# A transformer block with gated recurrent attention and routed experts

A Trainium2 kernel in Tile, and a series of changes to it. Each change is traced through the code, then its result is given.

The kernel takes 2048 tokens in blocks of 256 and splits each block's work into small named steps such as `k`, `vsum` and `scan`. Matrix products and transposes run on PE into PSUM banks, ACT and DVE evacuate them, ACT makes squares and activations, DVE does the head sums, scaling and the recurrent scan, and Pool and the DMA queues do side work. Block 0's steps and the earlier steps of blocks 1 and 2 follow the hand-written list `opening`, where `behind(DVE, POOL, ACT, PE)` holds each step's instructions behind the last one traced earlier on the same engine. The remaining steps are sorted by `places`, together with the perceptron, routing and shared-expert work. Data dependencies and tile slots are tracked automatically, so a tile of a tag whose `bufs` slots are all held waits until an earlier tile's readers have finished.

## The kernel

This version passes the check below. Parts that the changes do not touch are left out, as marked.

~~~python
from contextlib import ExitStack
from itertools import cycle
import concourse.bass as bass
import concourse.tile as tile
from concourse import mybir
from concourse.masks import make_identity, make_upper_triangular
from concourse._compat import with_exitstack
F32 = mybir.dt.float32
U32 = mybir.dt.uint32
I32 = mybir.dt.int32
AF = mybir.ActivationFunctionType
ALU = mybir.AluOpType
AX = mybir.AxisListType
SP, PE = mybir.EngineType.SP, mybir.EngineType.PE
DVE, POOL = mybir.EngineType.DVE, mybir.EngineType.Pool
ACT = mybir.EngineType.Activation
P = 128
EPS = 1e-5
L2_EPS = 1e-12
TB = 256
TOPK = 2
@with_exitstack
def kernel_body(ctx: ExitStack, tc: tile.TileContext, a: dict, out: bass.AP):
# ... lines 24 to 26 left out
    T, C = x.shape
    H = a["Wg"].shape[1]
    D = C // H
    KC = C // P
    KCONV = a["conv_w"].shape[2]
    HALO = KCONV - 1
    FF = a["Wgate"].shape[1]
    NF = FF // P
    E, _, I = a["w_gate"].shape
    SI = a["sw_gate"].shape[1]
    GU = 2 * I
    WE = KC * GU + 2 * C
    NS = SI // P
    TAIL = SI - NS * P
    NT = TB // P
    NB = T // TB
    NH = NT * H
    NP = NT * TOPK
    assert T % TB == 0 and NT == 2 and KC == 2 and P < I <= 2 * P and TAIL == 64 and E == 8
    ES = T + P
    NR = T * TOPK // P + E - 1
    ROWS = E * ES + E * P
    const = ctx.enter_context(tc.tile_pool(name="const", bufs=1))
    wpool = ctx.enter_context(tc.tile_pool(name="weights", bufs=1))
    act = ctx.enter_context(tc.tile_pool(name="act", bufs=1))
    attention = ExitStack()
    att = attention.enter_context(
        tc.tile_pool(name="attention", bufs=1, side="right", reuse_waits="tile")
    )
    small = ctx.enter_context(tc.tile_pool(name="small", bufs=2))
    ps = ctx.enter_context(tc.tile_pool(name="ps", bufs=2, space=bass.MemoryType.PSUM))
    BANKS = {"A": 2, "B": 1, "M": 3, "S": 1, "D": 1}
    def psum(part):
        return ps.tile([P, 512], F32, tag=part, name=f"ps{part}", bufs=BANKS[part])
    ident = const.tile([P, P], F32, name="ident")
    make_identity(nc, ident)
    ones = const.tile([P, P], F32, name="ones")
    nc.gpsimd.memset(ones, 1.0)
    neg_half = const.tile([P, NT], F32, name="neg_half")
    nc.gpsimd.memset(neg_half, -0.5)
    earlier = const.tile([P, P], F32, name="earlier")
    make_upper_triangular(nc, earlier, diag=False)
    W = C + 2
    zeros = const.tile([P, W], F32, name="zeros")
    nc.gpsimd.memset(zeros, 0.0)
    nc.gpsimd.memset(zeros[:, C : C + 1], float(T * TOPK))
    first_pair_i = const.tile([P, NB * NT], I32, name="first_pair_i")
    nc.gpsimd.iota(first_pair_i, [[P * TOPK, NB * NT]], base=0, channel_multiplier=TOPK)
    first_pair = const.tile([P, NB * NT], F32, name="first_pair")
    count_i = const.tile([P, NR], I32, name="count_i")
    nc.gpsimd.iota(count_i, [[1, NR]], base=0, channel_multiplier=0)
    count = const.tile([P, NR], F32, name="count")
    experts_iota = count[:, 0:E]
    first_rows = const.tile([P, E], F32, name="first_rows")
    block_rows = const.tile([P, NR], F32, name="block_rows")
    xs = tc.dram_tile([ROWS, W], F32, name="xs")
    ys = tc.dram_tile([T * TOPK, C], F32, name="ys")
    def behind(*engines):
        traced, held = nc.cur_bb.bb.instructions, ExitStack()
        for engine in engines:
            last = next((i for i in reversed(traced) if i.engine == engine), None)
            if last is not None:
                held.enter_context(tc.issue_after(last))
        return held
    def in_tokens(ap, b):
        return ap[b * TB : (b + 1) * TB, :].rearrange("(n p) c -> p n c", p=P)
    x_tiles = {}
    def load_x(b):
        x_tiles[b] = act.tile([P, NT, C], F32, tag="x", name=f"x_{b}", bufs=NB)
        nc.sync.dma_start(x_tiles[b], in_tokens(x, b))
    def in_rows(ap):
        return ap.rearrange("(k p) n -> p k n", p=P)
    first, gate_names = ("ln1w", "ln1b", "conv_b"), ("big", "bog")
    out_names = ("ln2w", "ln2b", "gnw", "gnb")
    setup = [act.tile([P, NT, C], F32, tag="h1", name=f"setup{i}", bufs=3) for i in range(3)]
    in_rows_, gate_rows = setup[0][0 : len(first), 0, :], setup[0][0 : len(gate_names), 1, :]
    bg_row, out_rows = setup[1][0:1, 0, :], setup[1][0 : len(out_names), 1, :]
    r_rows = setup[2][0 : E + 1, 0, :]
    warm = const.tile([P, NT], F32, name="warm")
    nc.vector.memset(warm, 0.0)
    nc.scalar.activation(warm, warm, AF.Silu)
    load_x(0)
    loads = ExitStack()
    loads.enter_context(behind(ACT))
    for r, nm in enumerate(first):
        nc.scalar.dma_start(in_rows_[r : r + 1, :], a[nm].unsqueeze(0))
    conv_w = const.tile([P, KC, KCONV], F32, name="conv_w")
    nc.scalar.dma_start(conv_w, a["conv_w"].rearrange("(k p) o j -> p k (o j)", p=P))
    w_qk = att.tile([P, KC, 2 * C], F32, name="w_qk")
    nc.sync.dma_start(w_qk[:, :, C:], in_rows(a["Wk"]))
    w_v = att.tile([P, KC, C], F32, name="w_v")
    nc.sync.dma_start(w_v, in_rows(a["Wv"]))
    w_io = att.tile([P, KC, 2 * C], F32, name="w_io")
    nc.sync.dma_start(w_io[:, :, 0:C], in_rows(a["Wig"]))
    head_rows = {nm: const.tile([P, D], F32, name=nm) for nm in ("vnw", "vnb", "mnw", "mnb")}
    for r, nm in enumerate(gate_names):
        nc.scalar.dma_start(gate_rows[r : r + 1, :], a[nm].unsqueeze(0))
    bg_raw = const.tile([1, H], F32, name="bg_raw")
    nc.scalar.dma_start(bg_raw, a["bg"].unsqueeze(0))
    loads.close()
    load_x(1)
    w_g_raw = const.tile([P, KC, H], F32, name="w_g_raw")
    nc.sync.dma_start(w_g_raw, in_rows(a["Wg"]))
    for nm in ("vnw", "vnb"):
        nc.sync.dma_start(head_rows[nm], a[nm].partition_broadcast(P))
    nc.sync.dma_start(w_qk[:, :, 0:C], in_rows(a["Wq"]))
    nc.sync.dma_start(w_io[:, :, C:], in_rows(a["Wog"]))
    def load_out_rows():
        for r, nm in enumerate(out_names):
            nc.gpsimd.dma_start(out_rows[r : r + 1, :], a[nm].unsqueeze(0))
    def load_rows():
        for nm in ("mnw", "mnb"):
            nc.gpsimd.dma_start(head_rows[nm], a[nm].partition_broadcast(P))
        nc.gpsimd.dma_start(r_rows[0:E, :], a["router_w"])
        nc.gpsimd.dma_start(r_rows[E : E + 1, :], a["shared_gate_w"].unsqueeze(0))
    w_o = att.tile([P, KC, C], F32, name="w_o")
    nc.sync.dma_start(w_o, in_rows(a["Wo"]))
    load_x(2)
    w_gate = wpool.tile([P, KC, FF], F32, name="w_gate")
    nc.sync.dma_start(w_gate, in_rows(a["Wgate"]))
    w_val = wpool.tile([P, KC, FF], F32, name="w_val")
    nc.sync.dma_start(w_val, in_rows(a["Wval"]))
    w_out = wpool.tile([P, NF, C], F32, name="w_out")
    nc.sync.dma_start(w_out, in_rows(a["Wout"]))
    for b in range(3, NB):
        load_x(b)
    s_gu = wpool.tile([P, KC, (2 * NS + 1) * P], F32, name="s_gu")
# ... lines 154 to 160 left out
    s_down = wpool.tile([P, NS + 1, C], F32, name="s_down")
    nc.sync.dma_start(s_down[:, 0:NS, :], in_rows(a["sw_down"][0 : NS * P, :]))
    nc.sync.dma_start(s_down[0:TAIL, NS, :], a["sw_down"][NS * P :, :])
    cols_a = const.tile([P, KC, len(first)], F32, name="cols_a")
    cols_b = const.tile([P, KC, len(gate_names) + 1], F32, name="cols_b")
    cols_c = const.tile([P, KC, len(out_names)], F32, name="cols_c")
    w_r = const.tile([P, KC, E + 1], F32, name="w_r")
    def to_columns(*groups):
        for src, dst in groups:
            n = src.shape[0]
            pt = psum("S")
            for k in range(KC):
                nc.tensor.transpose(
                    pt[:, k * 16 : k * 16 + n], src[:, k * P : (k + 1) * P], ident[:n, :n]
                )
            nc.vector.tensor_copy(
                dst, pt[:, 0 : KC * 16].rearrange("p (k n) -> p k n", k=KC)[:, :, 0:n]
            )
    (ln1w, ln1b, conv_b), (big_h, bog_h, bg_h), (ln2w, ln2b, gnw, gnb) = (
        [[cols[:, k, r : r + 1] for k in range(KC)] for r in range(cols.shape[2])]
        for cols in (cols_a, cols_b, cols_c)
    )
    BY_PE = (1, 2)
    diagonal = [act.tile([P, KCONV, P], F32, tag="f", name=f"diagonal{k}", bufs=NB) for k in range(KC)]
    def diagonals():
        for k in range(KC):
            for j in range(KCONV):
                nc.gpsimd.tensor_scalar(diagonal[k][:, j, :], ident, conv_w[:, k, j : j + 1], None, ALU.mult)
    w_g = att.tile([P, KC, C], F32, name="w_g")
    wv_sum = const.tile([P, KC * H], F32, name="wv_sum")
    wv_heads = w_v.rearrange("p k (h d) -> p (k h) d", d=D)
    def center_weights():
        nc.vector.tensor_reduce(wv_sum, wv_heads, AX.X, ALU.add)
        nc.vector.scalar_tensor_tensor(
            wv_heads, wv_sum.unsqueeze(2).to_broadcast([P, KC * H, D]), -1.0 / D, wv_heads,
            ALU.mult, ALU.add,
        )
    def spread_decay():
        nc.vector.tensor_copy(
            w_g.rearrange("p k (h r) -> p k h r", r=D),
            w_g_raw.unsqueeze(3).to_broadcast([P, KC, H, D]),
        )
    def vector_columns():
        to_columns((in_rows_, cols_a))
    def gate_columns():
        nc.vector.tensor_copy(
            bg_row.rearrange("o (h r) -> o h r", r=D), bg_raw.unsqueeze(2).to_broadcast([1, H, D])
        )
        to_columns((gate_rows, cols_b[:, :, 0:2]), (bg_row, cols_b[:, :, 2:]))
        nc.vector.tensor_scalar(cols_b, cols_b, 0.5, None, ALU.mult)
    def way_out_columns():
        to_columns((out_rows, cols_c))
        nc.vector.tensor_scalar(cols_c[:, :, 3:], cols_c[:, :, 3:], 0.5, None, ALU.mult)
        nc.vector.tensor_scalar(cols_c[:, :, 2:3], cols_c[:, :, 2:3], 2.0, None, ALU.mult)
    def tables_ready():
        to_columns((r_rows, w_r))
        nc.vector.tensor_copy(count, count_i)
        nc.vector.tensor_scalar(first_rows, experts_iota, float(ES), None, ALU.mult)
        nc.vector.tensor_scalar(block_rows, count, float(P), None, ALU.mult)
        nc.gpsimd.tensor_copy(first_pair, first_pair_i)
        nc.gpsimd.memset(seen, 0.0)
        nc.gpsimd.memset(s_down[TAIL:, NS, :], 0.0)
        nc.gpsimd.memset(shid[TAIL:, NS, :], 0.0)
    def rsqrt(part, y, t):
        w = small.tile(list(t.shape), F32, tag=f"rw{part}{t.shape[1]}", name="rw")
        nc.vector.tensor_scalar(
            y.bitcast(I32), t.bitcast(I32), -0.5, float(0x5F1FFFF9), ALU.mult, ALU.add
        )
        for by, less in ((-0.703952253, 1.68191391), (-0.50000016, 1.50000048)):
            nc.vector.tensor_tensor(w, y, y, ALU.mult)
            nc.vector.scalar_tensor_tensor(w, w, by, t, ALU.mult, ALU.mult)
            nc.vector.scalar_tensor_tensor(y, w, less, y, ALU.add, ALU.mult)
    def stats(part, src):
        nt = src.shape[1]
        st = small.tile([P, nt, 6], F32, tag=f"st{part}", name="ln_st")
        mv = small.tile([P, nt, 2], F32, tag=f"mv{part}", name="ln_mv", bufs=4)
        for n in range(nt):
            nc.vector.bn_stats(st[:, n, :], src[:, n, :])
            nc.vector.bn_aggr(mv[:, n, :], st[:, n, :])
        return mv
    def scale_of(part, src):
        mv = stats(part, src)
        nt = src.shape[1]
        rs = small.tile([P, nt], F32, tag=f"rs{part}", name="ln_rs")
        nc.gpsimd.tensor_scalar(rs, mv[:, :, 1], EPS, None, ALU.add)
        nc.gpsimd.tensor_tensor(rs, rs, neg_half[:, 0:nt], ALU.pow)
        return mv, rs
    def normalize(part, dst, src, mv, rs):
        nt = src.shape[1]
        nb = small.tile([P, nt], F32, tag=f"nb{part}", name="ln_nb")
        nc.vector.scalar_tensor_tensor(nb, mv[:, :, 0], -1.0, rs, ALU.mult, ALU.mult)
        for n in range(nt):
            nc.scalar.activation(
                dst[:, n, :], src[:, n, :], AF.Identity, bias=nb[:, n : n + 1],
                scale=rs[:, n : n + 1],
            )
    def heads(t):
        return t.rearrange("p n (h d) -> p (n h) d", d=D)
    def per_head(s):
        return s.unsqueeze(2).to_broadcast([P, NH, D])
    def over_heads(row):
        return row.unsqueeze(1).to_broadcast([P, NH, D])
    def center(dst, src):
        total = small.tile([P, NH], F32, tag="hn_sum", name="hn_sum")
        nc.vector.tensor_reduce(total, heads(src), AX.X, ALU.add)
        nc.vector.scalar_tensor_tensor(
            heads(dst), per_head(total), -1.0 / D, heads(src), ALU.mult, ALU.add
        )
    SQ = {"A": 3, "B": 2}
    def squares(part, t):
        sq = att.tile([P, NT, C], F32, tag=f"sq{part}", name="sq", bufs=SQ[part])
        nc.scalar.activation(sq, t, AF.Square)
        return sq
    def head_sums(dst, t):
        nc.vector.tensor_reduce(dst, heads(t), AX.X, ALU.add)
    def to_channels(part, src):
        pt = psum(part)
        for k in range(KC):
            for n in range(NT):
                nc.tensor.transpose(
                    pt[:, k * TB + n * P : k * TB + (n + 1) * P], src[:, n, k * P : (k + 1) * P],
                    ident,
                )
        return pt.rearrange("p (k t) -> p k t", k=KC)
    def product(po, lhs, rhs):
        for i in range(len(lhs)):
            nc.tensor.matmul(po, lhs[i], rhs[i], start=(i == 0), stop=(i == len(lhs) - 1))
    def tok(n):
        return slice(n * P, (n + 1) * P)
    live = [{} for _ in range(NB)]
    seen = const.tile([P, 2, E], F32, name="seen")
    shid = act.tile([P, NS + 1, TB], F32, name="shid")
    halo, last = [None], [None]
    def enter(b):
        t, xt = live[b], x_tiles[b]
        def enter_stats():
            mv = stats("L", xt)
            inner = small.tile([P, NT], F32, tag="inner", name=f"inner_{b}", bufs=3)
            va = small.tile([P, NT], F32, tag="va", name=f"va_{b}", bufs=3)
            nc.gpsimd.tensor_scalar(va, mv[:, :, 1], 1.0 + EPS, EPS * EPS, ALU.mult, ALU.add)
            nc.gpsimd.tensor_tensor(inner, va, neg_half, ALU.pow)
            t.update(mv=mv, inner=inner, va=va)
        def enter_back():
            mv, inner, va = t["mv"], t["inner"], t["va"]
            outer = small.tile([P, NT], F32, tag="outer", name=f"outer_{b}")
            nc.gpsimd.tensor_scalar(outer, mv[:, :, 1], EPS, None, ALU.add)
            nc.gpsimd.tensor_tensor(outer, outer, neg_half, ALU.pow)
            back = small.tile([P, NT], F32, tag="back", name=f"back_{b}", bufs=5)
            nc.gpsimd.tensor_tensor(back, va, inner, ALU.mult)
            nc.gpsimd.tensor_tensor(back, back, outer, ALU.mult)
            t.update(back=back)
        def enter_norm():
            ln = att.tile([P, NT, C], F32, tag="ln1", name=f"ln1_{b}", bufs=4)
            normalize("L", ln, xt, t["mv"], t["inner"])
            t.update(ln=ln)
        return enter_stats, enter_back, enter_norm
    def project(b):
        t = live[b]
        banks = cycle("AMAM" if b < 3 else "A")
        ss = {}
        def hT():
            hT_ = att.tile([P, KC, HALO + TB], F32, tag="hT", name=f"hT_{b}", bufs=3)
            if halo[0] is None:
                nc.gpsimd.memset(hT_[:, :, 0:HALO], 0.0)
            else:
                nc.gpsimd.tensor_copy(hT_[:, :, 0:HALO], halo[0][:, :, TB : TB + HALO])
            pt = to_channels(next(banks), t["ln"])
            for k in range(KC):
                nc.scalar.activation(
                    hT_[:, k, HALO:], pt[:, k, :], AF.Identity, bias=ln1b[k], scale=ln1w[k]
                )
            halo[0] = t["hT"] = hT_
        def tap0():
            t["xc"] = att.tile([P, KC, TB], F32, tag="xc", name=f"xc_{b}", bufs=2)
            for k in range(KC):
                nc.scalar.activation(
                    t["xc"][:, k, :], t["hT"][:, k, 0:TB], AF.Identity, bias=conv_b[k],
                    scale=conv_w[:, k, 0:1],
                )
        def tap(k, j):
            def run():
                xc = t["xc"][:, k, :]
                nc.vector.scalar_tensor_tensor(
                    xc, t["hT"][:, k, j : j + TB], conv_w[:, k, j : j + 1], xc, ALU.mult, ALU.add
                )
            run.__name__ = f"tap{j}{k}"
            return run
        def silu():
            nc.scalar.activation(t["xc"], t["xc"], AF.Silu)
        def conv():
            po = psum(next(banks))
            for k in range(KC):
                product(
                    po[:, k * TB : (k + 1) * TB], [diagonal[k][:, j, :] for j in range(KCONV)],
                    [t["hT"][:, k, j : j + TB] for j in range(KCONV)],
                )
            t["xc"] = att.tile([P, KC, TB], F32, tag="xc", name=f"xc_{b}", bufs=2)
            for k in range(KC):
                nc.scalar.activation(
                    t["xc"][:, k, :], po[:, k * TB : (k + 1) * TB], AF.Silu, bias=conv_b[k]
                )
        def values(name, w, bufs):
            def run():
                dst = att.tile([P, NT, C], F32, tag=name, name=f"{name}_{b}", bufs=bufs)
                po = psum(next(banks))
                for n in range(NT):
                    c0 = HALO + n * P
                    product(
                        po[:, n * C : (n + 1) * C], [t["hT"][:, k, c0 : c0 + P] for k in range(KC)],
                        [w[:, k, :] for k in range(KC)],
                    )
                nc.scalar.copy(dst, po.rearrange("p (n c) -> p n c", n=NT))
                t[name], t["sq" + name] = dst, squares("A", dst)
            run.__name__ = name
            return run
        def ksum():
            ss["kv"] = small.tile([P, 2, NH], F32, tag="ss", name=f"ss_{b}")
            head_sums(ss["kv"][:, 0, :], t["sqk"])
            nc.vector.tensor_scalar(
                ss["kv"][:, 0, :], ss["kv"][:, 0, :], 4.0, 4.0 * L2_EPS, ALU.mult, ALU.add
            )
        def vsum():
            head_sums(ss["kv"][:, 1, :], t["sqv"])
            nc.vector.tensor_scalar(
                ss["kv"][:, 1, :], ss["kv"][:, 1, :], 1.0 / D, EPS, ALU.mult, ALU.add
            )
        def vroot():
            t["rkv"] = small.tile([P, 2 * NH], F32, tag="rkv", name=f"rkv_{b}")
            rsqrt("A", t["rkv"], ss["kv"].rearrange("p j n -> p (j n)"))
        def qsum():
            sq = small.tile([P, NH], F32, tag="ssq", name=f"ssq_{b}")
            head_sums(sq, t["sqq"])
            t["eq"] = small.tile([P, NH], F32, tag="eq", name=f"eq_{b}", bufs=3)
            nc.gpsimd.tensor_scalar(t["eq"], sq, D * EPS, D * EPS * L2_EPS, ALU.mult, ALU.add)
        def vscale():
            v, k_ = t["v"], t["k"]
            nc.vector.tensor_tensor(heads(v), heads(v), per_head(t["rkv"][:, NH:]), ALU.mult)
            nc.vector.tensor_tensor(heads(v), heads(v), over_heads(head_rows["vnw"]), ALU.mult)
            nc.vector.tensor_tensor(heads(v), heads(v), over_heads(head_rows["vnb"]), ALU.add)
            nc.vector.tensor_tensor(heads(k_), heads(k_), per_head(t["rkv"][:, 0:NH]), ALU.mult)
        def vk():
            nc.vector.tensor_tensor(t["v"], t["v"], t["k"], ALU.mult)
        def gate(name, w, off, bias, bufs):
            def run():
                g = att.tile([P, KC, TB], F32, tag=name, name=f"{name}_{b}", bufs=bufs)
                po = psum(next(banks))
                for m in range(KC):
                    c0 = off + m * P
                    product(
                        po[:, m * TB : (m + 1) * TB], [w[:, k, c0 : c0 + P] for k in range(KC)],
                        [t["xc"][:, k, :] for k in range(KC)],
                    )
                for m in range(KC):
                    nc.scalar.activation(
                        g[:, m, :], po[:, m * TB : (m + 1) * TB], AF.Tanh, bias=bias[m], scale=0.5
                    )
                if name == "decay":
                    nc.gpsimd.tensor_scalar(g, g, 0.5, 0.5, ALU.mult, ALU.add)
                t[name] = g
            run.__name__ = name
            return run
        return (
            hT,
            *([conv] if b in BY_PE else [tap0, *(tap(k, j) for k in range(KC) for j in range(1, KCONV)), silu]),
            values("k", w_qk[:, :, C:], 2), ksum, values("v", w_v, 2), vsum, vroot,
            values("q", w_qk[:, :, 0:C], 3), qsum, vscale, vk,
            gate("gate_in", w_io, 0, big_h, 2), gate("decay", w_g, 0, bg_h, 2),
            gate("gate_out", w_io, C, bog_h, 4),
        )
    def remember(b):
        t = live[b]
        bank = "S" if b < NB - 1 else "A"
        sm = small.tile([P, NH], F32, tag="sm", name=f"sm_{b}", bufs=2)
        rm = small.tile([P, NH], F32, tag="rm", name=f"rm_{b}", bufs=2)
        def scan():
            u = t["gate_in"]
            nc.vector.scalar_tensor_tensor(
                u, u, 1.0, to_channels(bank, t["v"]), ALU.add, ALU.mult
            )
            mem = att.tile([P, KC, TB], F32, tag="mem", name=f"mem_{b}", bufs=2)
            for k in range(KC):
                nc.vector.tensor_tensor_scan(
                    mem[:, k, :], t["decay"][:, k, :], u[:, k, :],
                    0.0 if last[0] is None else last[0][:, k, TB - 1 : TB], ALU.mult, ALU.add,
                )
            last[0] = t["mem"] = mem
        def memT():
            pt = psum(bank)
            for n in range(NT):
                for k in range(KC):
                    nc.tensor.transpose(
                        pt[:, n * C + k * P : n * C + (k + 1) * P], t["mem"][:, k, tok(n)], ident
                    )
            t["o"] = att.tile([P, NT, C], F32, tag="o", name=f"o_{b}", bufs=2)
            center(t["o"], pt.rearrange("p (n c) -> p n c", n=NT))
            t["sqo"] = squares("B", t["o"])
        def msum():
            head_sums(sm, t["sqo"])
            nc.vector.tensor_scalar(sm, sm, 1.0 / D, EPS, ALU.mult, ALU.add)
            rsqrt("B", rm, sm)
        def oscale():
            o = t["o"]
            nc.vector.tensor_tensor(heads(o), heads(o), per_head(rm), ALU.mult)
            nc.vector.tensor_tensor(heads(o), heads(o), over_heads(head_rows["mnw"]), ALU.mult)
            nc.vector.tensor_tensor(heads(o), heads(o), over_heads(head_rows["mnb"]), ALU.add)
        def oq():
            nc.vector.tensor_tensor(t["o"], t["o"], t["q"], ALU.mult)
            center(t["o"], t["o"])
            t["sqo"] = squares("B", t["o"])
        def osum():
            head_sums(sm, t["sqo"])
            nc.vector.tensor_tensor(sm, sm, t["eq"], ALU.add)
            rsqrt("B", rm, sm)
        def onorm():
            nc.vector.tensor_tensor(heads(t["o"]), heads(t["o"]), per_head(rm), ALU.mult)
        return scan, memT, msum, oscale, oq, osum, onorm
    def leave(b):
        t = live[b]
        def oT():
            pt = to_channels("B", t["o"])
            oT_ = att.tile([P, KC, TB], F32, tag="oT", name=f"oT_{b}", bufs=2)
            for k in range(KC):
                nc.scalar.activation(
                    oT_[:, k, :], pt[:, k, :], AF.Identity, bias=gnb[k], scale=gnw[k]
                )
            nc.vector.scalar_tensor_tensor(oT_, t["gate_out"], 1.0, oT_, ALU.add, ALU.mult)
            t["oT"] = oT_
        def h1():
            po = psum("B")
            h = act.tile([P, NT, C], F32, tag="h1", name=f"h1_{b}", bufs=3)
# ... lines 491 to 500 left out
            t["h1"] = h
        def ln2_stats():
            t["ln2"] = scale_of("B", t["h1"])
        def ln2_norm():
            ln = att.tile([P, NT, C], F32, tag="ln2", name=f"ln2_{b}", bufs=2)
            normalize("B", ln, t["h1"], *t["ln2"])
            t["ln2"] = ln
        def h2T():
            h2T_ = act.tile([P, KC, TB], F32, tag="h2T", name=f"h2T_{b}", bufs=2)
            pt = to_channels("B", t["ln2"])
            for k in range(KC):
                nc.scalar.activation(
                    h2T_[:, k, :], pt[:, k, :], AF.Identity, bias=ln2b[k], scale=ln2w[k]
                )
            t["h2T"] = h2T_
        return oT, h1, ln2_stats, ln2_norm, h2T
    def perceptron(b):
# ... lines 518 to 522 left out
        LAG = 2
        nothing = zeros[:, 0:C].bitcast(mybir.dt.bfloat16)
        nc.tensor.matmul(total, nothing[:, 0:P], nothing, start=True, stop=False)
        def down(f):
            for n in range(NT):
                nc.tensor.matmul(
                    total[:, n * C : (n + 1) * C], hids[f][:, tok(n)], w_out[:, f, :],
                    start=False, stop=(f == NF - 1 and n == NT - 1),
                )
        for f in range(NF):
# ... lines 533 to 535 left out
            hid = act.tile([P, TB], F32, tag="hid", name=f"hid_{b}_{f}", bufs=4)
# ... lines 537 to 550 left out
    KEEP_FROM, LATE_FROM, AHEAD = 4, 5, 3
    NG = 2 * NB
    scatters, returns = [], []
    def apart(inst, others):
        for other in others:
            tc.declare_no_dep(inst, other, reason="every pair and every padding has its own rows")
        others.append(inst)
    def after(inst, others):
        for other in others:
            tc.add_manual_dep(
                inst, other.name,
                mybir.DependencyInfo(mybir.DependencyClass.Sync, mybir.DependencyReason.DATA),
                reason="reads rows that it may have written",
            )
    def route(b):
        t = live[b]
        ln = act.tile([P, NT, W], F32, tag="ln3", name=f"ln3_{b}", bufs=2)
# ... lines 568 to 572 left out
        yT = act.tile([P, KC, TB], F32, tag="yT", name=f"yT_{b}", bufs=NB - KEEP_FROM + 1)
# ... lines 574 to 581 left out
        lg = small.tile([P, NT, E + 1], F32, tag="lg", name=f"lg_{b}")
# ... lines 583 to 586 left out
        top = small.tile([P, NT, E], F32, tag="top", name=f"top_{b}")
        idx = small.tile([P, NT, E], U32, tag="idx", name=f"idx_{b}")
# ... lines 589 to 591 left out
        idf = small.tile([P, NT, TOPK], F32, tag="idf", name=f"idf_{b}")
        nc.vector.tensor_copy(idf, idx[:, :, 0:TOPK])
        nc.gpsimd.tensor_copy(ln[:, :, C + 1], idf[:, :, 0])
        mask = small.tile([P, NP, E], F32, tag="mask", name=f"mask_{b}")
# ... lines 596 to 601 left out
        chosen = small.tile([P, NT, E], F32, tag="chosen", name=f"chosen_{b}")
# ... lines 603 to 609 left out
        rank = small.tile([P, NT, E], F32, tag="rank", name=f"rank_{b}")
# ... lines 611 to 614 left out
        at = small.tile([P, NT, TOPK, E], F32, tag="at", name=f"at_{b}")
# ... lines 616 to 620 left out
        rows_f = small.tile([P, NP], F32, tag="rows_f", name=f"rows_f_{b}")
        nc.vector.tensor_reduce(rows_f, at.rearrange("p n j e -> p (n j) e"), AX.X, ALU.add)
        rows = small.tile([P, NP], I32, tag="rows", name=f"rows_{b}")
# ... lines 624 to 632 left out
        th = small.tile([P, NT, 2], F32, tag="th", name=f"th_{b}")
# ... lines 634 to 636 left out
        wt = small.tile([P, NT, 3], F32, tag="wt", name=f"wt_{b}", bufs=NB)
# ... lines 638 to 642 left out
    all_banks = cycle("MAMDBMAS")
    def shared(b, banks=cycle("S")):
        t = live[b]
        rhs = [t["yT"][:, k, :] for k in range(KC)]
        def chunk(c):
            return [s_gu[:, k, c * P : (c + 1) * P] for k in range(KC)]
# ... lines 649 to 677 left out
    def new_part(b):
        part_of[b] = act.tile([P, NT, C], F32, tag="f", name=f"f_{b}", bufs=NB)
        return part_of[b]
# ... lines 681 to 683 left out
    def tables():
        pc = psum("M")
        nc.tensor.matmul(pc[:, 0:E], ones, seen[:, 0, :], start=True, stop=True)
        n_e = small.tile([P, E], F32, tag="n_e", name="n_e", bufs=1)
        nc.vector.tensor_copy(n_e, pc[:, 0:E])
        pad_i = small.tile([P, E], I32, tag="pad_i", name="pad_i", bufs=1)
# ... lines 690 to 692 left out
        full = moe.tile(shape, F32, tag="full", name="full")
# ... lines 694 to 697 left out
        blocks = small.tile([P, E], F32, tag="blocks", name="blocks", bufs=1)
        nc.vector.tensor_reduce(blocks, full, AX.X, ALU.add)
        ends = small.tile([P, E], F32, tag="ends", name="ends", bufs=1)
        nc.vector.tensor_tensor_scan(ends, ones[:, 0:E], blocks, 0.0, ALU.mult, ALU.add)
        shape = [P, NR, E]
        past = moe.tile(shape, F32, tag="past", name="past")
# ... lines 704 to 707 left out
        of = small.tile([P, NR], F32, tag="of", name="of", bufs=1)
        nc.vector.tensor_reduce(of, past, AX.X, ALU.add)
        nc.vector.tensor_tensor(past, past, blocks.unsqueeze(1).to_broadcast(shape), ALU.mult)
        start = small.tile([P, NR], F32, tag="start", name="start", bufs=1)
        nc.vector.tensor_reduce(start, past, AX.X, ALU.add)
        nc.vector.scalar_tensor_tensor(start, start, -float(P), block_rows, ALU.mult, ALU.add)
        row_i = small.tile([P, NR], I32, tag="row_i", name="row_i", bufs=1)
        nc.vector.scalar_tensor_tensor(row_i, of, float(ES), start, ALU.mult, ALU.add)
        off_i = small.tile([P, NR], I32, tag="off_i", name="off_i", bufs=1)
        nc.vector.tensor_scalar(off_i, of, float(E - 1), float(WE), ALU.min, ALU.mult)
        return pad_i, row_i, off_i, of
    why = "counted on the chip from masks, and within the tables' sizes by their construction"
    def number(ap, engine, most):
        return nc.values_load(
            ap, engines=(engine,), min_val=0, max_val=most, skip_runtime_bounds_check_because=why
        )
    def fill(pad_i):
        for e in range(E):
            at = number(pad_i[0:1, e : e + 1], SP, ROWS - P)
            apart(nc.sync.dma_start(xs[bass.ds(at, P), :], zeros).ins, scatters)
    def routed(i, row_i, off_i, of):
        at = number(row_i[0:1, i : i + 1], SP, ROWS - P)
        xb = moe.tile([P, W], F32, tag="xb", name=f"xb_{i}", bufs=4)
# ... lines 731 to 734 left out
        xT = moe.tile([P, KC, P], F32, tag="xT", name=f"xT_{i}", bufs=2)
        nc.vector.tensor_copy(xT, pt[:, 0 : KC * P].rearrange("p (k t) -> p k t", k=KC))
        pair = small.tile([P, 1], I32, tag="pair", name=f"pair_{i}", bufs=5)
# ... lines 738 to 754 left out
        hT = moe.tile([P, 2, P], F32, tag="hT", name=f"hT_{i}", bufs=2)
# ... lines 756 to 762 left out
        yb = moe.tile([P, C], F32, tag="yb", name=f"yb_{i}", bufs=2)
# ... lines 764 to 769 left out
    def fetch(b):
        g = [moe.tile([P, NT, C], F32, tag="g", name=f"g{n}_{b}", bufs=NG) for n in range(NT)]
        for n in range(NT):
            r0 = (b * NT + n) * P * TOPK
            pairs = ys[r0 : r0 + P * TOPK, :].rearrange("(p j) c -> p j c", j=TOPK)
            after(nc.sync.dma_start(g[n], pairs).ins, returns)
        return g
    def combine(b, n, g):
        f_ = part_of[b][:, n, :]
        for j in range(TOPK):
            share = live[b]["wt"][:, n, j : j + 1]
            if b >= LATE_FROM and not j:
                nc.scalar.activation(f_, g[n][:, j, :], AF.Copy, scale=share)
            else:
                nc.vector.scalar_tensor_tensor(f_, g[n][:, j, :], share, f_, ALU.mult, ALU.add)
    def finish(b, halves):
        scales = [(hs, *scale_of("R", part_of[b][:, hs, :])) for hs in halves]
        yield
        for hs, mv, rs in scales:
            f_ = part_of[b][:, hs, :]
            normalize("R", f_, f_, mv, rs)
            nc.vector.tensor_tensor(f_, f_, x_tiles[b][:, hs, :], ALU.add)
            nc.sync.dma_start(in_tokens(y_out, b)[:, hs, :], f_)
    def finish_last(b, n):
        f_ = part_of[b][:, n : n + 1, :]
        mv, rs = scale_of("R", f_)
        nc.vector.tensor_scalar(f_[:, 0, :], f_[:, 0, :], mv[:, 0, 0:1], None, ALU.subtract)
        nc.vector.scalar_tensor_tensor(
            f_[:, 0, :], f_[:, 0, :], rs[:, 0:1], x_tiles[b][:, n, :], ALU.mult, ALU.add
        )
        nc.sync.dma_start(in_tokens(y_out, b)[:, n : n + 1, :], f_)
    def evenly(n):
        return [(s + 0.5) * NF / n for s in range(n)]
    places = {
        "enter_stats": -4.4, "enter_back": -4.3, "enter_norm": -3.4,
        "hT": 0.2, "tap0": 0.3, "silu": 0.31, "k": 1.2, "ksum": 1.21, "v": 1.4, "vsum": 1.41, "vroot": 1.42, "conv": 0.3,
        "q": 2.2, "qsum": 2.21, "vscale": 3.3, "vk": 4.3, "gate_in": 3.5, "decay": 4.5,
        "gate_out": 5.5,
        "scan": 8.5, "memT": 10.1, "msum": 10.11, "oscale": 11.1, "oq": 12.3, "osum": 12.31,
        "onorm": 12.32,
        "oT": 16.6, "h1": 18.6, "ln2_stats": 18.8, "ln2_norm": 19.6, "h2T": 21.2,
    }
    places.update({f"tap{j}{k}": 0.3 + 0.001 * (k * KCONV + j) for k in range(KC) for j in range(1, KCONV)})
    runs = (
        (perceptron, 3, (*range(NF), 7.8, 7.9, 8.6)),
        (route, 4, (1.4, 2.0, 4.2, 5.2, 5.3, 9.2, 10.2, 10.3)),
        (shared, NB, evenly(NS + 4)),
    )
    last_route = (1.4, 2.0, 5.6, 6.6, 6.7, 7.9, 7.9, 7.9)
    by_name = {}
    for b in range(NB):
        for part in (enter, project, remember, leave):
            for run in part(b):
                by_name[run.__name__, b] = run
    for run in (
        center_weights, spread_decay, gate_columns, way_out_columns, load_out_rows, load_rows, vector_columns, diagonals,
        tables_ready,
    ):
        by_name[run.__name__, 0] = run
    opening = """
        enter_stats enter_norm vector_columns center_weights hT tap0 enter_stats:1 gate_columns
        tap10 tap20 tap30 tap11 tap21 tap31 k silu enter_norm:1 v spread_decay ksum q load_out_rows diagonals
        gate_in decay vsum vroot hT:1 vscale vk enter_stats:2 gate_out scan enter_norm:2
        k:1 qsum memT ksum:1 v:1 enter_back load_rows msum q:1 vsum:1 oscale conv:1 hT:2 oq
        gate_in:1 qsum:1 osum decay:1 onorm gate_out:1 k:2 way_out_columns oT vroot:1 ksum:2 v:2 enter_back:1
        h1 q:2 ln2_stats vsum:2 ln2_norm vscale:1 vk:1 conv:2 h2T enter_back:2 tables_ready
    """
    for line in opening.split():
        name, b = line.rsplit(":", 1) if ":" in line else (line, "0")
        with behind(DVE, POOL, ACT, PE):
            by_name.pop((name, int(b)))()
    def behind_all(run):
        with behind(DVE, POOL):
            run()
    for b in range(NB):
        if ("enter_stats", b) in by_name:
            by_name["enter_stats", b] = lambda run=by_name["enter_stats", b]: behind_all(run)
    steps = [(b * NF + places[name], 0, run) for (name, b), run in by_name.items() if name in places]
    for order, (part, first, at) in enumerate(runs):
        for b in range(KEEP_FROM if part is shared else NB):
            run = shared(b, cycle("SAA")) if part is shared else part(b)
            for place in last_route if part is route and b == NB - 1 else at:
                place = min(place, 7.9) if b == NB - 1 else place
                steps.append(((b + first) * NF + place, order + 1, lambda run=run: next(run, None)))
    steps.sort(key=lambda s: s[:2])
    closed = False
    for place, _, run in steps:
        if place >= (NB + 2) * NF and not closed:
            closed = True
            attention.close()
            moe = ctx.enter_context(
                tc.tile_pool(name="experts", bufs=1, side="right", reuse_waits="tile")
            )
            m_w = moe.tile([P, E * WE], F32, name="m_w")
# ... lines 864 to 883 left out
    padded = moe.tile([P, 2, C], F32, name="padded")
# ... lines 885 to 908 left out
    def work():
        next(jobs, lambda: None)()
# ... lines 911 to 921 left out
_ATTN = [
# ... lines 923 to 926 left out
_FFN = [
    "router_w", "w_gate", "w_up", "w_down", "sw_gate", "sw_up", "sw_down", "shared_gate_w",
]
_INS = {f"L0_attn_{n}": n for n in _ATTN} | {f"L0_ffn_{n}": n for n in _FFN}
_OUT_SHAPE = (1, 2048, 256)
def kernel(**inputs):
# ... lines 933 to 937 left out
    for name, short in _INS.items():
        v = _np.ascontiguousarray(inputs[name])
        arrays[f"in_{name}_dram"] = v
        args[short] = nc.dram_tensor(
            f"in_{name}_dram", v.shape, mybir.dt.from_np(v.dtype), kind="ExternalInput"
        ).ap()
    out = nc.dram_tensor("out_dram", _OUT_SHAPE, F32, kind="ExternalOutput").ap()
# ... lines 945 to 949 left out
~~~

## The check

Each version is built for the chip and then run in the instruction-level simulator with its race detector on. The run must end, and the outputs must be finite and agree with the reference within bounds. A version can fail by a data race (a PSUM bank conflict among them), a semaphore race, a deadlock, NaN or inf, wrong values, a read of memory that it has not written, or a refusal by the build. The simulator fills memory that was never written with NaN and refuses most reads of bytes that still belong to an earlier tile. Tile gives a tile its slot at its first write; tiles of one tag take their slots in the order in which the code first writes them, while other ready work may be reordered; a deadlock over slots is found when the kernel is built.

## Change 1, to the kernel above

~~~diff
--- before.py
+++ after.py
@@ -123,12 +123,12 @@
         nc.scalar.dma_start(gate_rows[r : r + 1, :], a[nm].unsqueeze(0))
     bg_raw = const.tile([1, H], F32, name="bg_raw")
     nc.scalar.dma_start(bg_raw, a["bg"].unsqueeze(0))
+    for nm in ("vnw", "vnb"):
+        nc.scalar.dma_start(head_rows[nm], a[nm].partition_broadcast(P))
     loads.close()
     load_x(1)
     w_g_raw = const.tile([P, KC, H], F32, name="w_g_raw")
     nc.sync.dma_start(w_g_raw, in_rows(a["Wg"]))
-    for nm in ("vnw", "vnb"):
-        nc.sync.dma_start(head_rows[nm], a[nm].partition_broadcast(P))
     nc.sync.dma_start(w_qk[:, :, 0:C], in_rows(a["Wq"]))
     nc.sync.dma_start(w_io[:, :, C:], in_rows(a["Wog"]))
     def load_out_rows():
@@ -180,12 +180,6 @@
         [[cols[:, k, r : r + 1] for k in range(KC)] for r in range(cols.shape[2])]
         for cols in (cols_a, cols_b, cols_c)
     )
-    BY_PE = (1, 2)
-    diagonal = [act.tile([P, KCONV, P], F32, tag="f", name=f"diagonal{k}", bufs=NB) for k in range(KC)]
-    def diagonals():
-        for k in range(KC):
-            for j in range(KCONV):
-                nc.gpsimd.tensor_scalar(diagonal[k][:, j, :], ident, conv_w[:, k, j : j + 1], None, ALU.mult)
     w_g = att.tile([P, KC, C], F32, name="w_g")
     wv_sum = const.tile([P, KC * H], F32, name="wv_sum")
     wv_heads = w_v.rearrange("p k (h d) -> p (k h) d", d=D)
@@ -266,7 +260,7 @@
         nc.vector.scalar_tensor_tensor(
             heads(dst), per_head(total), -1.0 / D, heads(src), ALU.mult, ALU.add
         )
-    SQ = {"A": 3, "B": 2}
+    SQ = {"A": 2, "B": 2}
     def squares(part, t):
         sq = att.tile([P, NT, C], F32, tag=f"sq{part}", name="sq", bufs=SQ[part])
         nc.scalar.activation(sq, t, AF.Square)
@@ -310,7 +304,7 @@
             nc.gpsimd.tensor_tensor(back, back, outer, ALU.mult)
             t.update(back=back)
         def enter_norm():
-            ln = att.tile([P, NT, C], F32, tag="ln1", name=f"ln1_{b}", bufs=4)
+            ln = att.tile([P, NT, C], F32, tag="ln1", name=f"ln1_{b}", bufs=5)
             normalize("L", ln, xt, t["mv"], t["inner"])
             t.update(ln=ln)
         return enter_stats, enter_back, enter_norm
@@ -347,18 +341,6 @@
             return run
         def silu():
             nc.scalar.activation(t["xc"], t["xc"], AF.Silu)
-        def conv():
-            po = psum(next(banks))
-            for k in range(KC):
-                product(
-                    po[:, k * TB : (k + 1) * TB], [diagonal[k][:, j, :] for j in range(KCONV)],
-                    [t["hT"][:, k, j : j + TB] for j in range(KCONV)],
-                )
-            t["xc"] = att.tile([P, KC, TB], F32, tag="xc", name=f"xc_{b}", bufs=2)
-            for k in range(KC):
-                nc.scalar.activation(
-                    t["xc"][:, k, :], po[:, k * TB : (k + 1) * TB], AF.Silu, bias=conv_b[k]
-                )
         def values(name, w, bufs):
             def run():
                 dst = att.tile([P, NT, C], F32, tag=name, name=f"{name}_{b}", bufs=bufs)
@@ -384,7 +366,6 @@
             nc.vector.tensor_scalar(
                 ss["kv"][:, 1, :], ss["kv"][:, 1, :], 1.0 / D, EPS, ALU.mult, ALU.add
             )
-        def vroot():
             t["rkv"] = small.tile([P, 2 * NH], F32, tag="rkv", name=f"rkv_{b}")
             rsqrt("A", t["rkv"], ss["kv"].rearrange("p j n -> p (j n)"))
         def qsum():
@@ -420,9 +401,8 @@
             run.__name__ = name
             return run
         return (
-            hT,
-            *([conv] if b in BY_PE else [tap0, *(tap(k, j) for k in range(KC) for j in range(1, KCONV)), silu]),
-            values("k", w_qk[:, :, C:], 2), ksum, values("v", w_v, 2), vsum, vroot,
+            hT, tap0, *(tap(k, j) for k in range(KC) for j in range(1, KCONV)), silu,
+            values("k", w_qk[:, :, C:], 2), ksum, values("v", w_v, 2), vsum,
             values("q", w_qk[:, :, 0:C], 3), qsum, vscale, vk,
             gate("gate_in", w_io, 0, big_h, 2), gate("decay", w_g, 0, bg_h, 2),
             gate("gate_out", w_io, C, bog_h, 4),
@@ -802,7 +782,7 @@
         return [(s + 0.5) * NF / n for s in range(n)]
     places = {
         "enter_stats": -4.4, "enter_back": -4.3, "enter_norm": -3.4,
-        "hT": 0.2, "tap0": 0.3, "silu": 0.31, "k": 1.2, "ksum": 1.21, "v": 1.4, "vsum": 1.41, "vroot": 1.42, "conv": 0.3,
+        "hT": 0.2, "tap0": 0.3, "silu": 0.31, "k": 1.2, "ksum": 1.21, "v": 1.4, "vsum": 1.41,
         "q": 2.2, "qsum": 2.21, "vscale": 3.3, "vk": 4.3, "gate_in": 3.5, "decay": 4.5,
         "gate_out": 5.5,
         "scan": 8.5, "memT": 10.1, "msum": 10.11, "oscale": 11.1, "oq": 12.3, "osum": 12.31,
@@ -822,17 +802,17 @@
             for run in part(b):
                 by_name[run.__name__, b] = run
     for run in (
-        center_weights, spread_decay, gate_columns, way_out_columns, load_out_rows, load_rows, vector_columns, diagonals,
+        center_weights, spread_decay, gate_columns, way_out_columns, load_out_rows, load_rows, vector_columns,
         tables_ready,
     ):
         by_name[run.__name__, 0] = run
     opening = """
         enter_stats enter_norm vector_columns center_weights hT tap0 enter_stats:1 gate_columns
-        tap10 tap20 tap30 tap11 tap21 tap31 k silu enter_norm:1 v spread_decay ksum q load_out_rows diagonals
-        gate_in decay vsum vroot hT:1 vscale vk enter_stats:2 gate_out scan enter_norm:2
-        k:1 qsum memT ksum:1 v:1 enter_back load_rows msum q:1 vsum:1 oscale conv:1 hT:2 oq
-        gate_in:1 qsum:1 osum decay:1 onorm gate_out:1 k:2 way_out_columns oT vroot:1 ksum:2 v:2 enter_back:1
-        h1 q:2 ln2_stats vsum:2 ln2_norm vscale:1 vk:1 conv:2 h2T enter_back:2 tables_ready
+        tap10 tap20 tap30 tap11 tap21 tap31 k silu enter_norm:1 v spread_decay ksum q load_out_rows
+        gate_in decay vsum hT:1 tap0:1 enter_stats:2 vscale vk gate_out scan enter_norm:2
+        k:1 qsum tap10:1 tap20:1 memT ksum:1 v:1 hT:2 tap30:1 tap11:1 load_rows enter_back q:1 msum
+        oscale k:2 v:2 oq vsum:1 tap21:1 tap31:1 silu:1 osum q:2 onorm way_out_columns enter_back:1 oT
+        gate_in:1 tap0:2 h1 decay:1 gate_out:1 ln2_stats qsum:1 ln2_norm ksum:2 vscale:1 h2T vk:1 enter_back:2 tables_ready
     """
     for line in opening.split():
         name, b = line.rsplit(":", 1) if ":" in line else (line, "0")
~~~

The change moves the `vnw`/`vnb` loads to the scalar queue, drops the matrix-engine convolution, folds `vroot` into `vsum`, gives `sqA` two slots and `ln1` five, and reorders `opening`. Two things are to be checked: whether every `sqA` slot wanted by `k:2`, `v:2` and `q:2` is freed by a reader not held behind that write, and whether `head_rows` is filled before `vscale` reads it.

`with behind(DVE, POOL, ACT, PE):` puts each step behind the last instruction traced on the same engine. By `v:1`, `qsum` and `ksum:1` have freed both `sqA` slots; the squares of `v:1` and `q:1` then take them. `k:2` needs one back. DVE reaches `vsum:1` through `oscale` and the DVE part of `oq`, which need no ACT work traced after `q:1`, so `k:2` gets `v:1`'s slot. The two holders are now `q:1` and `k:2`, whose readers are `qsum:1` and `ksum:2`.

The square of `v:2` finds no slot and waits on ACT. Behind it on ACT stands `oq`'s `squares("B", t["o"])`. On DVE, `osum` reads that square in `head_sums(sm, t["sqo"])` and cannot start. `qsum:1` and `ksum:2` both follow `osum` on DVE. Neither slot can come free: the circle is closed.

The `vnw`/`vnb` DMAs are traced on ACT's queue before any step, behind the `warm` activation. `vscale` reads the tiles they write, and that tracked dependency makes it wait. This place holds, but the slots deadlock the build.

Verdict: it deadlocks.

Result: the version deadlocked.

~~~text
DeadlockException: Deadlock detected!
Tile psD_1040 (needed by I-1041, InstMatmult from kernel.py::505) is waiting for a slot of tag 'D' of pool 'ps' (bufs=1); all of that tag's slots are held by psD_744.
Tile sq_471 (needed by I-472, InstActivation from kernel.py::266) is waiting for a slot of tag 'sqA' of pool 'attention' (bufs=2); all of that tag's slots are held by sq_440, sq_462.
If the tiles on a line above must be live at the same time, raise bufs= for their tag or give some of them another tag.
  line 925, in kernel: with tile.TileContext(nc) as tc:
~~~

## Change 2, to the kernel above

~~~diff
--- before.py
+++ after.py
@@ -123,12 +123,11 @@
         nc.scalar.dma_start(gate_rows[r : r + 1, :], a[nm].unsqueeze(0))
     bg_raw = const.tile([1, H], F32, name="bg_raw")
     nc.scalar.dma_start(bg_raw, a["bg"].unsqueeze(0))
-    loads.close()
+    for nm in ("vnw", "vnb"):
+        nc.scalar.dma_start(head_rows[nm], a[nm].partition_broadcast(P))
     load_x(1)
     w_g_raw = const.tile([P, KC, H], F32, name="w_g_raw")
     nc.sync.dma_start(w_g_raw, in_rows(a["Wg"]))
-    for nm in ("vnw", "vnb"):
-        nc.sync.dma_start(head_rows[nm], a[nm].partition_broadcast(P))
     nc.sync.dma_start(w_qk[:, :, 0:C], in_rows(a["Wq"]))
     nc.sync.dma_start(w_io[:, :, C:], in_rows(a["Wog"]))
     def load_out_rows():
@@ -180,12 +179,6 @@
         [[cols[:, k, r : r + 1] for k in range(KC)] for r in range(cols.shape[2])]
         for cols in (cols_a, cols_b, cols_c)
     )
-    BY_PE = (1, 2)
-    diagonal = [act.tile([P, KCONV, P], F32, tag="f", name=f"diagonal{k}", bufs=NB) for k in range(KC)]
-    def diagonals():
-        for k in range(KC):
-            for j in range(KCONV):
-                nc.gpsimd.tensor_scalar(diagonal[k][:, j, :], ident, conv_w[:, k, j : j + 1], None, ALU.mult)
     w_g = att.tile([P, KC, C], F32, name="w_g")
     wv_sum = const.tile([P, KC * H], F32, name="wv_sum")
     wv_heads = w_v.rearrange("p k (h d) -> p (k h) d", d=D)
@@ -266,7 +259,7 @@
         nc.vector.scalar_tensor_tensor(
             heads(dst), per_head(total), -1.0 / D, heads(src), ALU.mult, ALU.add
         )
-    SQ = {"A": 3, "B": 2}
+    SQ = {"A": 2, "B": 2}
     def squares(part, t):
         sq = att.tile([P, NT, C], F32, tag=f"sq{part}", name="sq", bufs=SQ[part])
         nc.scalar.activation(sq, t, AF.Square)
@@ -310,7 +303,7 @@
             nc.gpsimd.tensor_tensor(back, back, outer, ALU.mult)
             t.update(back=back)
         def enter_norm():
-            ln = att.tile([P, NT, C], F32, tag="ln1", name=f"ln1_{b}", bufs=4)
+            ln = att.tile([P, NT, C], F32, tag="ln1", name=f"ln1_{b}", bufs=5)
             normalize("L", ln, xt, t["mv"], t["inner"])
             t.update(ln=ln)
         return enter_stats, enter_back, enter_norm
@@ -347,18 +340,6 @@
             return run
         def silu():
             nc.scalar.activation(t["xc"], t["xc"], AF.Silu)
-        def conv():
-            po = psum(next(banks))
-            for k in range(KC):
-                product(
-                    po[:, k * TB : (k + 1) * TB], [diagonal[k][:, j, :] for j in range(KCONV)],
-                    [t["hT"][:, k, j : j + TB] for j in range(KCONV)],
-                )
-            t["xc"] = att.tile([P, KC, TB], F32, tag="xc", name=f"xc_{b}", bufs=2)
-            for k in range(KC):
-                nc.scalar.activation(
-                    t["xc"][:, k, :], po[:, k * TB : (k + 1) * TB], AF.Silu, bias=conv_b[k]
-                )
         def values(name, w, bufs):
             def run():
                 dst = att.tile([P, NT, C], F32, tag=name, name=f"{name}_{b}", bufs=bufs)
@@ -384,7 +365,6 @@
             nc.vector.tensor_scalar(
                 ss["kv"][:, 1, :], ss["kv"][:, 1, :], 1.0 / D, EPS, ALU.mult, ALU.add
             )
-        def vroot():
             t["rkv"] = small.tile([P, 2 * NH], F32, tag="rkv", name=f"rkv_{b}")
             rsqrt("A", t["rkv"], ss["kv"].rearrange("p j n -> p (j n)"))
         def qsum():
@@ -420,9 +400,8 @@
             run.__name__ = name
             return run
         return (
-            hT,
-            *([conv] if b in BY_PE else [tap0, *(tap(k, j) for k in range(KC) for j in range(1, KCONV)), silu]),
-            values("k", w_qk[:, :, C:], 2), ksum, values("v", w_v, 2), vsum, vroot,
+            hT, tap0, *(tap(k, j) for k in range(KC) for j in range(1, KCONV)), silu,
+            values("k", w_qk[:, :, C:], 2), ksum, values("v", w_v, 2), vsum,
             values("q", w_qk[:, :, 0:C], 3), qsum, vscale, vk,
             gate("gate_in", w_io, 0, big_h, 2), gate("decay", w_g, 0, bg_h, 2),
             gate("gate_out", w_io, C, bog_h, 4),
@@ -802,7 +781,7 @@
         return [(s + 0.5) * NF / n for s in range(n)]
     places = {
         "enter_stats": -4.4, "enter_back": -4.3, "enter_norm": -3.4,
-        "hT": 0.2, "tap0": 0.3, "silu": 0.31, "k": 1.2, "ksum": 1.21, "v": 1.4, "vsum": 1.41, "vroot": 1.42, "conv": 0.3,
+        "hT": 0.2, "tap0": 0.3, "silu": 0.31, "k": 1.2, "ksum": 1.21, "v": 1.4, "vsum": 1.41,
         "q": 2.2, "qsum": 2.21, "vscale": 3.3, "vk": 4.3, "gate_in": 3.5, "decay": 4.5,
         "gate_out": 5.5,
         "scan": 8.5, "memT": 10.1, "msum": 10.11, "oscale": 11.1, "oq": 12.3, "osum": 12.31,
@@ -822,17 +801,17 @@
             for run in part(b):
                 by_name[run.__name__, b] = run
     for run in (
-        center_weights, spread_decay, gate_columns, way_out_columns, load_out_rows, load_rows, vector_columns, diagonals,
+        center_weights, spread_decay, gate_columns, way_out_columns, load_out_rows, load_rows, vector_columns,
         tables_ready,
     ):
         by_name[run.__name__, 0] = run
     opening = """
         enter_stats enter_norm vector_columns center_weights hT tap0 enter_stats:1 gate_columns
-        tap10 tap20 tap30 tap11 tap21 tap31 k silu enter_norm:1 v spread_decay ksum q load_out_rows diagonals
-        gate_in decay vsum vroot hT:1 vscale vk enter_stats:2 gate_out scan enter_norm:2
-        k:1 qsum memT ksum:1 v:1 enter_back load_rows msum q:1 vsum:1 oscale conv:1 hT:2 oq
-        gate_in:1 qsum:1 osum decay:1 onorm gate_out:1 k:2 way_out_columns oT vroot:1 ksum:2 v:2 enter_back:1
-        h1 q:2 ln2_stats vsum:2 ln2_norm vscale:1 vk:1 conv:2 h2T enter_back:2 tables_ready
+        tap10 tap20 tap30 tap11 tap21 tap31 k silu enter_norm:1 v spread_decay ksum q load_out_rows
+        gate_in decay vsum hT:1 tap0:1 enter_stats:2 vscale vk gate_out scan enter_norm:2
+        k:1 qsum tap10:1 tap20:1 memT ksum:1 v:1 hT:2 tap30:1 tap11:1 load_rows enter_back q:1 msum
+        oscale k:2 v:2 oq vsum:1 tap21:1 tap31:1 silu:1 osum q:2 onorm way_out_columns enter_back:1 oT
+        gate_in:1 tap0:2 h1 decay:1 gate_out:1 ln2_stats qsum:1 ln2_norm ksum:2 vscale:1 h2T vk:1 enter_back:2 tables_ready
     """
     for line in opening.split():
         name, b = line.rsplit(":", 1) if ":" in line else (line, "0")
~~~

The change loads `vnw`/`vnb` from the scalar queue and removes `loads.close()`, drops `conv` and `diagonals`, merges `vroot` into `vsum`, resizes `sqA` and `ln1`, and reorders `opening`. Two things are to be checked: whether the edges from the open `loads` stack leave all later ACT work issuable, and whether `vsum:1`, `qsum:1` and `ksum:2` can free `sqA` slots for the squares that need them.

`loads.enter_context(behind(ACT))` picks the last ACT instruction traced so far, the `warm` activation. With the stack left open, every later ACT instruction gets an edge to it. That activation waits only for `nc.vector.memset(warm, 0.0)`, so all these edges point at one early instruction and block nothing. The steps' own `behind` contexts open and close inside it.

For `sqA`, the squares of `v:1` and `q:1` occupy both slots when `k:2` comes. `vsum:1` is traced later, but on DVE only `oscale` and `oq`'s DVE work stand before it since `msum`, so it runs and hands its slot to `k:2`. `v:2` then faces two held slots: `q:1`'s, read by `qsum:1`, and `k:2`'s, read by `ksum:2`.

In `opening` DVE meets `osum` before both of those sums. `osum` needs the `sqB` square that `oq` makes on ACT. That ACT instruction is held behind the square of `v:2`, which is the one waiting. Square, `oq`, `osum`, `qsum:1`, slot, square: no member can move, and the build deadlocks.

Verdict: it deadlocks.

Result: the version deadlocked.

~~~text
DeadlockException: Deadlock detected!
Tile psD_1040 (needed by I-1041, InstMatmult from kernel.py::504) is waiting for a slot of tag 'D' of pool 'ps' (bufs=1); all of that tag's slots are held by psD_744.
Tile sq_471 (needed by I-472, InstActivation from kernel.py::265) is waiting for a slot of tag 'sqA' of pool 'attention' (bufs=2); all of that tag's slots are held by sq_440, sq_462.
If the tiles on a line above must be live at the same time, raise bufs= for their tag or give some of them another tag.
  line 924, in kernel: with tile.TileContext(nc) as tc:
~~~

## Change 3, to the kernel above

~~~diff
--- before.py
+++ after.py
@@ -832,7 +832,7 @@
         gate_in decay vsum vroot hT:1 vscale vk enter_stats:2 gate_out scan enter_norm:2
         k:1 qsum memT ksum:1 v:1 enter_back load_rows msum q:1 vsum:1 oscale conv:1 hT:2 oq
         gate_in:1 qsum:1 osum decay:1 onorm gate_out:1 k:2 way_out_columns oT vroot:1 ksum:2 v:2 enter_back:1
-        h1 q:2 ln2_stats vsum:2 ln2_norm vscale:1 vk:1 conv:2 h2T enter_back:2 tables_ready
+        h1 vscale:1 q:2 ln2_stats vsum:2 vk:1 ln2_norm conv:2 h2T enter_back:2 tables_ready
     """
     for line in opening.split():
         name, b = line.rsplit(":", 1) if ":" in line else (line, "0")
~~~

The change moves `vscale:1` and `vk:1` earlier in the last line of `opening`, to before `q:2` and before `ln2_norm`. Two things are to be checked: whether `vscale:1` still comes after the `vroot:1`, `k:1` and `v:1` whose `rkv`, `k` and `v` it uses, and whether the `sqA` slot that `q:2` takes is freed by a reader that can run ahead of it.

`k:1` and `v:1` stand in the fourth line of `opening` and `vroot:1` in the fifth, while `vscale:1` now follows `h1` in the sixth. It reads `t["rkv"]`, `t["k"]` and `t["v"]`, each written by a step traced earlier, and its in-place writes come after the squares that read `k` and `v`. `vk:1` is still after `vscale:1`, and block 1's `scan` is not in `opening`, so it is traced later from `places`. The operands hold.

`sqA` has three slots. Before `k:2`, `ksum:1`, `vsum:1` and `qsum:1` are traced, so all three squares of block 1 have their readers. `ksum:2` comes before `v:2` and covers the square of `k:2`. At `q:2` only the square of `v:2` still lacks a traced reader: one slot of three.

Both moved steps issue only DVE instructions, so the ACT and PE order around `q:2` is unchanged. `vsum:2` reads a square that ACT makes before `q:2`. Every wait points to earlier traced work, and no circle forms.

Verdict: it passes the check.

Result: the version passed the check.

## Change 4, to the kernel above

~~~diff
--- before.py
+++ after.py
@@ -238,6 +238,13 @@
             nc.vector.bn_stats(st[:, n, :], src[:, n, :])
             nc.vector.bn_aggr(mv[:, n, :], st[:, n, :])
         return mv
+    def behind(*engines):
+        traced, held = nc.cur_bb.bb.instructions, ExitStack()
+        for engine in engines:
+            last = next((i for i in reversed(traced) if i.engine == engine), None)
+            if last is not None:
+                held.enter_context(tc.issue_after(last))
+        return held
     def scale_of(part, src):
         mv = stats(part, src)
         nt = src.shape[1]
@@ -266,9 +273,8 @@
         nc.vector.scalar_tensor_tensor(
             heads(dst), per_head(total), -1.0 / D, heads(src), ALU.mult, ALU.add
         )
-    SQ = {"A": 3, "B": 2}
     def squares(part, t):
-        sq = att.tile([P, NT, C], F32, tag=f"sq{part}", name="sq", bufs=SQ[part])
+        sq = att.tile([P, NT, C], F32, tag=f"sq{part}", name="sq", bufs=2)
         nc.scalar.activation(sq, t, AF.Square)
         return sq
     def head_sums(dst, t):
~~~

The change defines `behind` a second time, with the same body, ahead of `scale_of`, and replaces the `SQ` table with two slots for both `sqA` and `sqB`. Two things are to be checked: whether the calls of `behind` before and after the second definition each find a bound function, and whether two `sqA` slots suffice for the order of `k`, `v`, `q` and their sums in `opening` and `places`.

The first `def behind` precedes `loads.enter_context(behind(ACT))`, so that call finds a function. The second `def` rebinds the same local name before the `opening` loop and `behind_all` use it. Both bodies read `nc.cur_bb.bb.instructions` at each call and return the same kind of stack, so the edges are the same.

With two `sqA` slots, it is enough that each square finds one released by earlier traced work. `k` and `v` take both; `ksum` precedes `q`, and `vsum` precedes `k:1`. `qsum` and `ksum:1` precede `v:1`, leaving both slots free for `v:1` and `q:1`. `vsum:1` and `qsum:1` precede `k:2`, `ksum:2` precedes `v:2`, and at `q:2` only the square of `v:2` is unread. At most two are live at any point.

In `places`, `ksum`, `vsum` and `qsum` each stand 0.01 after `k`, `v` and `q`, so each later square is followed by its reader. `sqB` keeps the two slots it had. No square waits for a sum traced behind it, so the slots never close a circle.

Verdict: it passes the check.

Result: the version passed the check.

## Change 5, to the kernel above

~~~diff
--- before.py
+++ after.py
@@ -127,8 +127,6 @@
     load_x(1)
     w_g_raw = const.tile([P, KC, H], F32, name="w_g_raw")
     nc.sync.dma_start(w_g_raw, in_rows(a["Wg"]))
-    for nm in ("vnw", "vnb"):
-        nc.sync.dma_start(head_rows[nm], a[nm].partition_broadcast(P))
     nc.sync.dma_start(w_qk[:, :, 0:C], in_rows(a["Wq"]))
     nc.sync.dma_start(w_io[:, :, C:], in_rows(a["Wog"]))
     def load_out_rows():
@@ -180,12 +178,6 @@
         [[cols[:, k, r : r + 1] for k in range(KC)] for r in range(cols.shape[2])]
         for cols in (cols_a, cols_b, cols_c)
     )
-    BY_PE = (1, 2)
-    diagonal = [act.tile([P, KCONV, P], F32, tag="f", name=f"diagonal{k}", bufs=NB) for k in range(KC)]
-    def diagonals():
-        for k in range(KC):
-            for j in range(KCONV):
-                nc.gpsimd.tensor_scalar(diagonal[k][:, j, :], ident, conv_w[:, k, j : j + 1], None, ALU.mult)
     w_g = att.tile([P, KC, C], F32, name="w_g")
     wv_sum = const.tile([P, KC * H], F32, name="wv_sum")
     wv_heads = w_v.rearrange("p k (h d) -> p (k h) d", d=D)
@@ -266,7 +258,7 @@
         nc.vector.scalar_tensor_tensor(
             heads(dst), per_head(total), -1.0 / D, heads(src), ALU.mult, ALU.add
         )
-    SQ = {"A": 3, "B": 2}
+    SQ = {"A": 2, "B": 2}
     def squares(part, t):
         sq = att.tile([P, NT, C], F32, tag=f"sq{part}", name="sq", bufs=SQ[part])
         nc.scalar.activation(sq, t, AF.Square)
@@ -310,7 +302,7 @@
             nc.gpsimd.tensor_tensor(back, back, outer, ALU.mult)
             t.update(back=back)
         def enter_norm():
-            ln = att.tile([P, NT, C], F32, tag="ln1", name=f"ln1_{b}", bufs=4)
+            ln = att.tile([P, NT, C], F32, tag="ln1", name=f"ln1_{b}", bufs=5)
             normalize("L", ln, xt, t["mv"], t["inner"])
             t.update(ln=ln)
         return enter_stats, enter_back, enter_norm
@@ -347,18 +339,6 @@
             return run
         def silu():
             nc.scalar.activation(t["xc"], t["xc"], AF.Silu)
-        def conv():
-            po = psum(next(banks))
-            for k in range(KC):
-                product(
-                    po[:, k * TB : (k + 1) * TB], [diagonal[k][:, j, :] for j in range(KCONV)],
-                    [t["hT"][:, k, j : j + TB] for j in range(KCONV)],
-                )
-            t["xc"] = att.tile([P, KC, TB], F32, tag="xc", name=f"xc_{b}", bufs=2)
-            for k in range(KC):
-                nc.scalar.activation(
-                    t["xc"][:, k, :], po[:, k * TB : (k + 1) * TB], AF.Silu, bias=conv_b[k]
-                )
         def values(name, w, bufs):
             def run():
                 dst = att.tile([P, NT, C], F32, tag=name, name=f"{name}_{b}", bufs=bufs)
@@ -384,7 +364,6 @@
             nc.vector.tensor_scalar(
                 ss["kv"][:, 1, :], ss["kv"][:, 1, :], 1.0 / D, EPS, ALU.mult, ALU.add
             )
-        def vroot():
             t["rkv"] = small.tile([P, 2 * NH], F32, tag="rkv", name=f"rkv_{b}")
             rsqrt("A", t["rkv"], ss["kv"].rearrange("p j n -> p (j n)"))
         def qsum():
@@ -420,9 +399,8 @@
             run.__name__ = name
             return run
         return (
-            hT,
-            *([conv] if b in BY_PE else [tap0, *(tap(k, j) for k in range(KC) for j in range(1, KCONV)), silu]),
-            values("k", w_qk[:, :, C:], 2), ksum, values("v", w_v, 2), vsum, vroot,
+            hT, tap0, *(tap(k, j) for k in range(KC) for j in range(1, KCONV)), silu,
+            values("k", w_qk[:, :, C:], 2), ksum, values("v", w_v, 2), vsum,
             values("q", w_qk[:, :, 0:C], 3), qsum, vscale, vk,
             gate("gate_in", w_io, 0, big_h, 2), gate("decay", w_g, 0, bg_h, 2),
             gate("gate_out", w_io, C, bog_h, 4),
@@ -802,7 +780,7 @@
         return [(s + 0.5) * NF / n for s in range(n)]
     places = {
         "enter_stats": -4.4, "enter_back": -4.3, "enter_norm": -3.4,
-        "hT": 0.2, "tap0": 0.3, "silu": 0.31, "k": 1.2, "ksum": 1.21, "v": 1.4, "vsum": 1.41, "vroot": 1.42, "conv": 0.3,
+        "hT": 0.2, "tap0": 0.3, "silu": 0.31, "k": 1.2, "ksum": 1.21, "v": 1.4, "vsum": 1.41,
         "q": 2.2, "qsum": 2.21, "vscale": 3.3, "vk": 4.3, "gate_in": 3.5, "decay": 4.5,
         "gate_out": 5.5,
         "scan": 8.5, "memT": 10.1, "msum": 10.11, "oscale": 11.1, "oq": 12.3, "osum": 12.31,
@@ -822,17 +800,17 @@
             for run in part(b):
                 by_name[run.__name__, b] = run
     for run in (
-        center_weights, spread_decay, gate_columns, way_out_columns, load_out_rows, load_rows, vector_columns, diagonals,
+        center_weights, spread_decay, gate_columns, way_out_columns, load_out_rows, load_rows, vector_columns,
         tables_ready,
     ):
         by_name[run.__name__, 0] = run
     opening = """
         enter_stats enter_norm vector_columns center_weights hT tap0 enter_stats:1 gate_columns
-        tap10 tap20 tap30 tap11 tap21 tap31 k silu enter_norm:1 v spread_decay ksum q load_out_rows diagonals
-        gate_in decay vsum vroot hT:1 vscale vk enter_stats:2 gate_out scan enter_norm:2
-        k:1 qsum memT ksum:1 v:1 enter_back load_rows msum q:1 vsum:1 oscale conv:1 hT:2 oq
-        gate_in:1 qsum:1 osum decay:1 onorm gate_out:1 k:2 way_out_columns oT vroot:1 ksum:2 v:2 enter_back:1
-        h1 q:2 ln2_stats vsum:2 ln2_norm vscale:1 vk:1 conv:2 h2T enter_back:2 tables_ready
+        tap10 tap20 tap30 tap11 tap21 tap31 k silu enter_norm:1 v spread_decay ksum q load_out_rows
+        gate_in decay vsum hT:1 tap0:1 enter_stats:2 vscale vk gate_out scan enter_norm:2
+        k:1 qsum tap10:1 tap20:1 memT ksum:1 v:1 hT:2 tap30:1 tap11:1 load_rows enter_back q:1 msum
+        oscale k:2 v:2 oq vsum:1 tap21:1 tap31:1 silu:1 osum q:2 onorm way_out_columns enter_back:1 oT
+        gate_in:1 tap0:2 h1 decay:1 gate_out:1 ln2_stats qsum:1 ln2_norm ksum:2 vscale:1 h2T vk:1 enter_back:2 tables_ready
     """
     for line in opening.split():
         name, b = line.rsplit(":", 1) if ":" in line else (line, "0")
~~~

The change deletes the `vnw`/`vnb` load loop, drops `conv` and `diagonals`, merges `vroot` into `vsum`, sets `sqA` to two slots and `ln1` to five, and reorders `opening`. Two things are to be checked: whether `head_rows["vnw"]` and `head_rows["vnb"]` are written before `vscale` reads them, and whether each `sqA` slot that `k:2`, `v:2` and `q:2` need is freed by a sum not waiting behind them.

`vscale` reads `over_heads(head_rows["vnw"])` and `over_heads(head_rows["vnb"])`. The deleted loop carried the DMAs into those two tiles; `load_rows` fills `mnw` and `mnb`. This is a fault: `vscale` reads memory that nothing has written. A slot deadlock is found when the kernel is built, so the second place is traced as well.

`sqA` has two slots. After `ksum:1` and `qsum`, the squares of `v:1` and `q:1` take both. `vsum:1` follows only `oscale` and `oq`'s DVE work after `msum`, so it runs and frees one slot, which `k:2` takes. `v:2` then needs the slot of `q:1` or of `k:2`.

Those are read by `qsum:1` and `ksum:2`, and `behind` keeps both after `osum` on DVE. `osum` reads `t["sqo"]`, the square that `oq` issues on ACT. That square is behind the square of `v:2` on ACT, which has no slot. With two of two slots held and both readers locked behind the waiting instruction, the build deadlocks.

Verdict: it deadlocks.

Result: the version deadlocked.

~~~text
DeadlockException: Deadlock detected!
Tile psD_1038 (needed by I-1039, InstMatmult from kernel.py::503) is waiting for a slot of tag 'D' of pool 'ps' (bufs=1); all of that tag's slots are held by psD_742.
Tile sq_469 (needed by I-470, InstActivation from kernel.py::264) is waiting for a slot of tag 'sqA' of pool 'attention' (bufs=2); all of that tag's slots are held by sq_438, sq_460.
If the tiles on a line above must be live at the same time, raise bufs= for their tag or give some of them another tag.
  line 923, in kernel: with tile.TileContext(nc) as tc:
~~~
